# A change to a kernel

A Trainium2 kernel in raw Bass. Each change is traced through the code before it is run; then its result is given, and at the end why.

## The inputs

The reference program's inputs, by name, type and shape:

~~~text
x: float32 [1250, 1024]
src: int32 [41250]
dst: int32 [41250]
edge_weight: float32 [41250]
L0_gnn_bias: float32 [1024]
L0_mix_W_qkv: float32 [1024, 3072]
L0_mix_qn_w: float32 [1024]
L0_mix_kn_w: float32 [1024]
L0_mix_W_out: float32 [1024, 1024]
L0_mix_b_out: float32 [1024]
L0_ffn_norm_scale: float32 [1024]
L0_ffn_gate_w: float32 [1024, 8]
L0_ffn_gate_b: float32 [8]
L0_ffn_mlp1_w: float32 [8, 1024, 512]
L0_ffn_mlp1_b: float32 [8, 512]
L0_ffn_mlp2_w: float32 [8, 256, 1024]
L0_ffn_mlp2_b: float32 [8, 1024]
~~~

## The kernel

This version passes the check below. Parts that the changes do not touch are left out, as marked.

~~~python
from contextlib import ExitStack
import concourse.bass as bass
from concourse import mybir
F32 = mybir.dt.float32
F16 = mybir.dt.float16
I32 = mybir.dt.int32
U32 = mybir.dt.uint32
ALU = mybir.AluOpType
ACT = mybir.ActivationFunctionType
AX = mybir.AxisListType
ENG = mybir.EngineType
P = 128
N, D = 1250, 1024
TT = 125
NT = N // TT
KT = D // P
# ... lines 17 to 19 left out
E, HID = 8, 256
# ... lines 21 to 29 left out
STEPS = (GROUPS + 2) * G
# ... lines 31 to 33 left out
AW = 2 * TT
# ... lines 35 to 37 left out
BLOCKS = (2 * N + E * (P - 1)) // P
SLOTS = BLOCKS * P
# ... lines 40 to 44 left out
A_AT = 40000
B_AT = A_AT + 65536
C_AT = B_AT + 32768
S_AT = C_AT + 32768
TOP = 212800
def build_gps_layer(nc, x, src, dst, edge_weight, gnn_bias, w_qkv, qn_w, kn_w, w_flat, b_out,
                    norm_scale, gate_w, gate_b, mlp1_b, mlp2_b, out):
    scratch = lambda name, shape, dt: nc.dram_tensor(name, shape, dt, kind="Internal").ap()
# ... lines 53 to 55 left out
    base_dram = scratch("base_dram", [N, D], F32)
    y_dram = scratch("y_dram", [SLOTS, D], F32)
    with ExitStack() as ctx:
        arena = ctx.enter_context(nc.sbuf_tensor("arena", [P, TOP // 4], F32))
        bank = [ctx.enter_context(nc.psum_tensor(f"bank{b}", [P, 512], F32)) for b in range(8)]
        sem = lambda name: ctx.enter_context(nc.semaphore(name))
        def view(at, shape, dt=F32):
            size = 2 if dt == F16 else 4
            n = 1
            for s in shape:
                n *= s
            assert at % 4 == 0 and at + n * size <= TOP, (at, shape)
            v = arena[:, at // 4:at // 4 + -(-n * size // 4)]
            if dt != F32:
                v = v.bitcast(dt)
            v = v[:, 0:n]
            if len(shape) == 2:
                v = v.rearrange("p (a b) -> p a b", a=shape[0])
            if len(shape) == 3:
                v = v.rearrange("p (a b c) -> p a b c", a=shape[0], b=shape[1])
            return v
        class Place:
            def __init__(self, at, end):
                self.at, self.end = at, end
            def __call__(self, shape, dt=F32):
                n = 2 if dt == F16 else 4
                for s in shape:
                    n *= s
                v = view(self.at, shape, dt)
                self.at += -(-n // 32) * 32
                assert self.at <= self.end, (self.at, self.end)
                return v
        S = Place(S_AT, TOP)
# ... lines 89 to 99 left out
        table_at = S.at
# ... lines 101 to 118 left out
        C = Place(C_AT, S_AT)
# ... lines 120 to 133 left out
        xs = [B([D]) for _ in range(2)]
        xn = [B([D]) for _ in range(2)]
        B.at = b_work
        knw = B([D])
        kw = B([512])
        kt_ = [B([D], F16) for _ in range(2)]
        vt_ = [B([PAIRS, 130], F16) for _ in range(2)]
        junk = B([512], F16)
        B.at = b_work
        u32 = [B([GW]) for _ in range(2)]
        usq = [B([GW]) for _ in range(2)]
# ... lines 145 to 147 left out
        wo = view(B_AT, [2, KT, D], F16)
        acc_part = view(table_at, [2, WINDOWS // 8, 8 * P], F16)
        T = Place(table_at, TOP)
        xm = [T([D]) for _ in range(2)]
        xn2 = T([D])
        tm = [T([D]) for _ in range(2)]
# ... lines 154 to 159 stand in the diff
        arena16 = arena[:, :].bitcast(F16)
        C = Place(C_AT, S_AT)
        bias = C([3 * BIAS])
        T = C
# ... lines 164 to 170 stand in the diff
        rowT = [T2([2, KT, P], F16) for _ in range(2)]
        ysb = [T2([D]) for _ in range(2)]
        R = Place(24576, A_AT)
        oh = [R([NT, E]) for _ in range(2)]
        both = R([NT, E]); rank = R([NT, E]); tot = R([NT, E]); pre = R([NT, E])
        cnt = R([E]); cnt_i = R([E], I32); nblk = R([E]); cum = R([E + 1])
        ge = R([BLOCKS, E - 1]); moved = R([BLOCKS, E - 1]); moves = R([2, E - 1])
        e_iota = R([NT, E]); b_iota = R([BLOCKS]); expf = R([BLOCKS]); expf2 = R([BLOCKS]); offf = R([2, BLOCKS])
        slot_f = R([2 * NT]); slot_i = R([2 * NT], I32); tok_of = R([BLOCKS], I32)
        slot_p = R([2, 2 * NT], I32); slot_pf = R([2, 2 * NT])
# ... lines 181 to 188 stand in the diff
        xt_psum = sem("xt_psum"); xt_hi = sem("xt_hi"); xt_done = sem("xt_done")
        stage_in = [sem(f"stage_in{h}") for h in range(2)]
        part_hi = sem("part_hi"); part_lo = [sem(f"part_lo{h}") for h in range(2)]; wkv_scaled = sem("wkv_scaled"); piece_scaled = sem("piece_scaled"); piece_done = sem("piece_done"); last_done = sem("last_done")
        part_out = [sem(f"part_out{h}") for h in range(2)]
# ... lines 193 to 220 left out
        w_slot_in = sem("w_slot_in"); expert_ready = sem("expert_ready")
        row_in = [sem(f"row_in{h}") for h in range(2)]; idx_ready = sem("idx_ready")
        rt_psum = sem("rt_psum"); rt_hi = sem("rt_hi"); rt_done = sem("rt_done")
        h_mm = sem("h_mm"); h_evac = sem("h_evac"); glu_ready = sem("glu_ready"); sg_ready = sem("sg_ready")
# ... lines 225 to 233 stand in the diff
                self.eng, self.s, self.base, self.n = eng, s, 0, 0
            def done(self, ins):
                self.n += 1
                ins.then_inc(self.s, 1)
                self.eng.wait_ge(self.s, self.base + self.n)
            def enter(self, i, per):
                self.start = self.base + self.n if not hasattr(self, "start") else self.start
                self.base, self.n, self.per = self.start + i * per, 0, per
            def leave(self, iters):
                assert self.n == self.per, (self.n, self.per)
                self.base, self.n = self.start + iters * self.per, 0
                del self.start
        def apart(eng):
            eng.sem_inc(passed, 1)
        def tok(i, n=TT):
            return bass.ds(i * TT, n)
        x_rows = x.rearrange("(i p) d -> i p d", p=TT)
        out_rows = out.rearrange("(i p) d -> i p d", p=TT)
        t_rows = t_dram.rearrange("(i p) d -> i p d", p=TT)
        base_rows = base_dram.rearrange("(i p) d -> i p d", p=TT)
        wkv_rows = w_qkv.rearrange("(k p) c -> k p c", p=P)
        def tile_dma(eng, to, frm, s):
            for a, b in ((0, 112), (112, TT)):
                eng.dma_start(to[a:b], frm[a:b]).then_inc(s, 16)
# ... lines 258 to 261 left out
        def _(sp):
# ... lines 263 to 274 left out
            def load_wkv(m, h, seen=None):
                if seen is not None:
                    sp.wait_ge(part_lo[h], seen)
                sp.dma_start(stage[h], wkv_rows[bass.ds(m, 1), :, D:3 * D].rearrange("o p c -> (o p) c")).then_inc(stage_in[h], 16)
# ... lines 279 to 290 left out
            def ask(m, h):
# ... lines 292 to 295 left out
                sp.dma_start(stage[h], w_flat[bass.ds(m, 1)].rearrange("o p c -> (o p) c")).then_inc(stage_in[h], 16)
            def store(m, h, last=False):
                sp.wait_ge(*((last_done, h + 1) if last else (piece_done, m + 1)))
                for hl in range(2):
                    sp.dma_start(split_dram[hl, bass.ds(m, 1)].rearrange("o p c -> (o p) c"), part[h][:, hl, :]).then_inc(part_out[h], 16)
# ... lines 301 to 316 left out
            def load_wq(t, h):
                for hl in range(2):
                    sp.dma_start(wq[h][:, hl, :, :], split_dram[hl, bass.ds(t, 1), :, h * D:(h + 1) * D].rearrange("o p (k c) -> (o p) k c", c=P)).then_inc(wq_in[h], 16)
# ... lines 320 to 337 left out
            def load_wo(half):
                for hl in range(2):
                    for m in range(N_PIECE_O):
                        sp.dma_start(wo[:, hl, 2 * m:2 * m + 2, half * 512:half * 512 + 512],
                                     split_dram[hl, N_PIECE_Q + m].rearrange("p (k c) -> p k c", c=D)[:, :, half * 512:half * 512 + 512]).then_inc(wo_in[half], 16)
# ... lines 343 to 348 left out
            for half in range(2):
# ... lines 350 to 354 left out
                for hl in range(2):
                    sp.dma_start(wg[:, hl, :, half * 512:half * 512 + 512],
                                 wg_dram[hl].rearrange("(k p c) -> p k c", p=P, c=D)[:, :, half * 512:half * 512 + 512]).then_inc(wg_in[half], 16)
# ... lines 358 to 363 left out
            def load_expert(e, s):
                w1, w2 = eslot[e % 3]
                for hl in range(2):
                    for m in range(2):
                        sp.dma_start(w1[:, hl, m * PIECE:(m + 1) * PIECE], split_dram[hl, N_PIECE_Q + N_PIECE_O + 2 * e + m]).then_inc(s, 16)
# ... lines 369 to 374 stand in the diff
                sp.wait_ge(base_ready, i + 1)
                tile_dma(sp, row_of(base_rows, i), xm[h], base_out[h])
            with sp.Fori(0, NT // 2 - 1) as t:
                for h in range(2):
                    store_mixed(2 * t + h, h)
                    sp.wait_ge(base_out[h], 32 * (t + 1))
                    tile_dma(sp, xm[h], row_of(x_rows, 2 * t + h + 2), xm_in[h])
            sp.wait_ge(at_done, START + AT_UNITS)
# ... lines 383 to 385 left out
            def load_bias(e, s):
                at = e % 3 * BIAS
                sp.dma_start(bias[:, at:at + 2 * HID], mlp1_b[e * 2 * HID:(e + 1) * 2 * HID].partition_broadcast(P)).then_inc(s, 16)
                sp.dma_start(bias[:, at + 2 * HID:at + BIAS], mlp2_b[e * D:(e + 1) * D].partition_broadcast(P)).then_inc(s, 16)
            sp.wait_ge(mix_mm, 2 * NT)
            load_bias(0, w_slot_in)
            sp.wait_ge(w_slot_in, 128)
            sp.sem_inc(expert_ready, 1)
# ... lines 394 to 399 stand in the diff
            for e in (1, 2):
                load_expert(e, w_slot_in)
# ... lines 402 to 409 stand in the diff
                sp.wait_ge(y_ready, START + done)
                load_expert(e, w_slot_in)
# ... lines 412 to 422 stand in the diff
            for s in (q_split, at_done):
                pool.sem_inc(s, START)
            pool.memset(dst_i[:, 2, :], 2047).then_inc(pool_step, 1)
            pool.memset(src_i[:, 2, :], 0).then_inc(pool_step, 1)
# ... lines 427 to 435 left out
            pool.affine_select(out=upper, in_=upper, pattern=[[1, P]], compare_op=ALU.is_gt, fill=0.0,
# ... lines 437 to 446 left out
            with pool.Fori(0, KT // 2) as t:
                pool.wait_ge(part_hi, 2 * t + 2)
                pool.tensor_tensor(wkv[:, 1, bass.ds(2 * t + 1, 1), :].rearrange("p o c -> p (o c)"), stage[1],
                                   wkv[:, 0, bass.ds(2 * t + 1, 1), :].rearrange("p o c -> p (o c)"), ALU.subtract).then_inc(part_lo[1], 1)
            pool.wait_ge(table_done, 1)
            pool.memset(w_acc, 0.0).then_inc(acc_zero, 1)
            def piece_lo(t, h, a=0, b=PIECE):
                if a == 0:
                    pool.wait_ge(part_hi, KT + 2 * t + h + 1)
                ins = pool.tensor_tensor(part[h][:, 1, a:b], stage[h][:, a:b], part[h][:, 0, a:b], ALU.subtract)
                if b == PIECE:
                    ins.then_inc(piece_done, 1)
# ... lines 459 to 466 left out
            pool.wait_ge(kv_used, START + NT)
# ... lines 468 to 474 left out
            def q_lo(t, pieces=True):
                for u in range(6):
                    h, g = divmod(u, 3)
                    a, n = GRP[g]
                    pool.wait_ge(q_evac, START + 6 * t + u + 1)
                    pool.tensor_tensor(ut[:, 1, bass.ds(2 * t + h, 1), a:a + n].rearrange("p o n -> p (o n)"),
                                       u32[u % 2][:, 0:n],
                                       ut[:, 0, bass.ds(2 * t + h, 1), a:a + n].rearrange("p o n -> p (o n)"),
                                       ALU.subtract).then_inc(q_split, 1)
                    pool.tensor_tensor(qss[:, g, 0:n], qss[:, g, 0:n], usq[u % 2][:, 0:n], ALU.add).then_inc(q_split, 1)
                    pool.wait_ge(q_split, START + 2 * (6 * t + u) + 2)
                    if pieces and g > 0:
                        piece_lo(12 + t, h, (g - 1) * PIECE // 2, g * PIECE // 2)
            with pool.Fori(0, KT // 2 - 1) as t:
                q_lo(t)
            q_lo(KT // 2 - 1, pieces=False)
            def attend_lo(j, g, unit):
                pool.wait_ge(at_hi, unit + 1)
                pool.tensor_tensor(ut[:, 1, j, bass.ds(g * AW, AW)], att[j % 2], ut[:, 0, j, bass.ds(g * AW, AW)],
                                   ALU.subtract).then_inc(at_done, 1)
            for j in range(PAIRS):
                attend_lo(j, 0, j)
# ... lines 497 to 502 stand in the diff
            def mix_out(i, h):
                pool.wait_ge(xn2_ready, i + 1)
                pool.tensor_tensor(xm[h][0:TT], xm[h][0:TT], xn2[0:TT], ALU.add).then_inc(base_ready, 1)
            mix_in(0, 0, 0)
            mix_in(1, 1, 0)
            with pool.Fori(0, NT // 2 - 1) as t:
# ... lines 509 to 516 left out
            for tile_, pattern, mult in ((e_iota, [[0, NT], [1, E]], 0), (b_iota, [[1, BLOCKS]], 0),
                                         (place_iota, [[1, P]], 0), (token_f, [[TT, NT]], 1)):
                pool.iota(tile_, pattern, base=0, channel_multiplier=mult,
                          allow_small_or_imprecise_dtypes=True).then_inc(route_iota, 1)
            for e in range(E - 1):
                for c, at in enumerate(([o // 2 for o in slot_off], [0, BIAS, 2 * BIAS])):
                    pool.memset(moves[:, c, e:e + 1], float(at[(e + 1) % 3] - at[e % 3])).then_inc(route_iota, 1)
            pool.wait_ge(tokens_ready, 1)
            pool.wait_ge(t_whole, 1)
            def gather(b, s):
                pool.tensor_copy(row_idx[s], tok_of[:, bass.ds(b, 1)]).then_inc(idx_ready, 1)
                pool.wait_ge(idx_ready, b + 1)
                apart(pool)
                pool.indirect_dma_start(out=rows[s], out_offset=None, in_=t_dram,
# ... lines 531 to 552 stand in the diff
                pe.sem_inc(s, START)
            pe.wait_ge(consts, 11)
            pe.wait_ge(table_step, 1)
            rows_of = [P, P, LAST_ROWS]
            for r in range(3):
                for q in range(r):
                    pe.matmul(bank[0][:, r:r + 1], ones[0:rows_of[q], :], n_win[0:rows_of[q], q:q + 1], start=(q == 0), stop=False)
                mm = pe.matmul(bank[0][:, r:r + 1], upper[0:rows_of[r], :], n_win[0:rows_of[r], r:r + 1], start=(r == 0), stop=True)
            mm.then_inc(table_mm, 1)
            pe.wait_ge(table_step, 2)
            def table_column(c):
                for r in range(3):
                    n = rows_of[r]
                    lhs, rhs = (ones[0:n, :], win_pick) if c == 3 else ((key_c, lo_c, ew)[c][0:n, r, :], pick)
                    mm = pe.matmul(bank[4 + c][:, 0:STEPS], lhs, rhs[0:n, r, :], start=(r == 0), stop=(r == 2))
                mm.then_inc(table_mm, 1)
            def xt_tile(i, h):
                pe.wait_ge(xn_ready, i + 1)
                pe.wait_ge(xt_done, i + 1)
                for k in range(KT):
                    mm = pe.transpose(bank[2 * h + k // 4][:, (k % 4) * TT:(k % 4 + 1) * TT], xn[h][0:TT, k * P:(k + 1) * P], ident[0:TT, 0:TT])
                mm.then_inc(xt_psum, 1)
# ... lines 575 to 589 left out
            def kv_unit(i, b, c0):
                for k in range(KT):
                    for n, (l, r) in enumerate(((0, 0), (0, 1), (1, 0))):
                        mm = pe.matmul(bank[b][0:TT, :], xt[:, l, k, tok(i)], wkv[:, r, k, c0:c0 + 512],
                                       start=(k == 0 and n == 0), stop=(k == KT - 1 and n == 2))
                mm.then_inc(kv_mm, 1)
            def kv_sums():
                for p in range(PAIRS):
                    for l, r in ((0, 0), (0, 1), (1, 0)):
                        mm = pe.matmul(bank[3 + p // 3][:, (p % 3) * 130:(p % 3) * 130 + 129], kt_[l][0:TT, p * P:(p + 1) * P],
                                       vt_[r][0:TT, p, 0:129], start=False, stop=False, skip_group_check=True)
                mm.then_inc(kv_used, 1)
            def steps(n, h):
                pe.wait_ge(hot_ready, n + 1)
                pe.wait_ge(acc_done, START + G * n)
                for j in range(G):
                    o = bank[6 + j // 4][:, (j % 4) * P:(j % 4 + 1) * P]
                    pe.matmul(o, one_hot[h][:, 1, :, j], one_hot[h][:, 0, :, j], start=True, stop=False)
                    mm = pe.matmul(o, one_hot[h][:, 2, :, j], one_hot[h][:, 0, :, j], start=False, stop=True)
                    if j % 4 == 3:
                        mm.then_inc(step_mm, 1)
# ... lines 611 to 629 left out
            def q_units(t, groups):
                for u in range(6):
# ... lines 632 to 635 left out
                    pe.wait_ge(q_evac, START + 6 * t + max(u - 2, 0))
                    for k in range(KT):
                        for c, (l, r) in enumerate(((0, 0), (1, 0), (0, 1))):
                            mm = pe.matmul(bank[u % 3][:, 0:n], wq[h][:, l, k, :], xt[:, r, k, a:a + n],
                                           start=(k == 0 and c == 0), stop=(k == KT - 1 and c == 2))
                    mm.then_inc(q_mm, 1)
# ... lines 642 to 646 left out
            pe.wait_ge(q_split, START + 6 * KT)
            pe.wait_ge(q_evac, START + 3 * KT)
# ... lines 649 to 651 left out
            def attend_unit(j, g, unit):
                o = bank[2 + j % 2]
                pe.wait_ge(at_f, START + (max(unit - 1, 0) if isinstance(unit, int) else unit - 1))
                for at, w in ((0, kvb), (256, ksb)):
                    for c, (l, r) in enumerate(((0, 0), (1, 0), (0, 1))):
                        mm = pe.matmul(o[:, at:at + AW], w[l][:, j, :], ut[:, r, j, bass.ds(g * AW, AW)], start=(c == 0), stop=(c == 2))
                mm.then_inc(at_mm, 1)
# ... lines 659 to 661 left out
            def mix_tile(i, h, t, attend=True):
                if h == 0:
                    pe.wait_ge(at_done, START + PAIRS * (t + 1))
                for half in range(2):
# ... lines 666 to 668 left out
                    for m, (a_, w_) in enumerate(((ut, wo), (xt, wg))):
# ... lines 670 to 674 left out
                        for k in range(KT):
                            for c, (l, r) in enumerate(((0, 0), (0, 1), (1, 0))):
                                mm = pe.matmul(bank[half][0:TT, :], a_[:, l, k, tok(i)], w_[:, r, k, c0:c0 + 512],
                                               start=(m == 0 and k == 0 and c == 0), stop=(m == 1 and k == KT - 1 and c == 2))
                        if m == 1:
                            mm.then_inc(mix_mm, 1)
            def gate_tile(i, h):
                pe.wait_ge(t_ready, i + 1)
                for k in range(KT):
                    mm = pe.transpose(bank[4 + k // 4][:, (k % 4) * TT:(k % 4 + 1) * TT], tm[h][0:TT, k * P:(k + 1) * P], ident[0:TT, 0:TT])
                mm.then_inc(tt_psum, 1)
            def gate_logits(i):
                pe.wait_ge(tt_done, i + 1)
                pe.wait_ge(gate_done, START + i)
                for k in range(KT):
                    for c, (l, r) in enumerate(((0, 0), (0, 1), (1, 0))):
                        mm = pe.matmul(bank[6][0:TT, 0:E], tt[:, l, k, :], gate_hl[:, r, k * E:(k + 1) * E],
                                       start=(k == 0 and c == 0), stop=(k == KT - 1 and c == 2))
                mm.then_inc(gate_mm, 1)
# ... lines 694 to 697 left out
            with pe.Fori(1, NT // 2 - 1) as t:
# ... lines 699 to 711 left out
            pe.wait_ge(route_mm, 1)
            pe.matmul(bank[0][0:TT, 0:NT * E], upper[0:TT, 0:TT], both[0:TT].rearrange("p a b -> p (a b)"), start=True, stop=True)
            pe.matmul(bank[1][:, 0:NT * E], ones[0:TT, :], both[0:TT].rearrange("p a b -> p (a b)"), start=True, stop=True).then_inc(route_mm, 1)
            pe.wait_ge(slots_ready, 1)
# ... lines 716 to 721 stand in the diff
                    mm = pe.transpose(bank[2 + 2 * s + k // 4][:, (k % 4) * P:(k % 4 + 1) * P], rows[s][:, k * P:(k + 1) * P], ident)
                mm.then_inc(rt_psum, 1)
            def up(b, s, off, half):
                if half == 0:
                    pe.wait_ge(rt_done, b + 1)
                    pe.wait_ge(h_evac, b)
                for k in range(4 * half, 4 * half + 4):
                    for c, (l, r) in enumerate(((0, 0), (0, 1), (1, 0))):
                        mm = pe.matmul(bank[6][:, :], rowT[s][:, l, k, :], arena16[:, bass.ds(off + (r * KT + k) * 512, 512)],
                                       start=(k == 0 and c == 0), stop=(k == KT - 1 and c == 2))
                if half == 1:
                    mm.then_inc(h_mm, 1)
            def act_T(b):
                pe.wait_ge(act_ready, b + 1)
                for k in range(2):
                    mm = pe.transpose(bank[7][:, k * P:(k + 1) * P], act[:, k * P:(k + 1) * P], ident)
                mm.then_inc(at_psum, 1)
            def down(b):
                off = pe.value_load(blk_i[0:1, bass.ds(b, 1)], min_val=0, max_val=TOP // 2 - 12288)
                pe.wait_ge(a_done, b + 1)
                pe.wait_ge(y_ready, START + b)
                for half in range(2):
                    for k in range(2):
                        for c, (l, r) in enumerate(((0, 0), (0, 1), (1, 0))):
                            mm = pe.matmul(bank[half][:, :], actT[:, l, k, :], arena16[:, bass.ds(off + 8192 + r * 2048 + k * D + half * 512, 512)],
                                           start=(k == 0 and c == 0), stop=(k == 1 and c == 2))
                mm.then_inc(y_mm, 1)
# ... lines 749 to 771 left out
        def _(act_e):
            a_ = act_e
            st = Steps(a_, act_step)
            for s in (q_evac, y_out[0], y_out[1]):
                a_.sem_inc(s, START)
# ... lines 777 to 833 left out
            a_.wait_ge(kv_used, START + NT)
            a_.wait_ge(kvb_zero, 4)
            for p in range(PAIRS):
                for r0 in (0, 64):
                    c0 = (p % 3) * 130 + r0
                    ins = a_.activation(kvb[0][r0:r0 + 64, p, r0:r0 + 64], bank[3 + p // 3][r0:r0 + 64, c0:c0 + 64], ACT.Copy, scale=2.0 ** -12)
            ins.then_inc(kvf_hi, 1)
# ... lines 841 to 843 left out
            def acc_part_hi(k):
                a_.activation(acc_part[:, 0, k, :], w_acc[:, k * D:(k + 1) * D], ACT.Copy).then_inc(acc_hi, 1)
            def q_turn(t, last=False):
                for u in range(6):
# ... lines 848 to 850 left out
                    a_.wait_ge(q_split, START + 2 * (6 * t + max(u - 1, 0)))
# ... lines 852 to 854 left out
                    a_.activation(u32[u % 2][:, 0:n], bank[u % 3][:, 0:n], ACT.Relu, scale=qnw[:, bass.ds(2 * t + h, 1)]).then_inc(q_evac, 1)
# ... lines 856 to 867 left out
            for g in range(3):
                a_.wait_ge(eps_mm, g + 1)
                a_.activation(eps_row[:, GRP[g][0]:sum(GRP[g])], bank[g][:, 0:GRP[g][1]], ACT.Sqrt, bias=eps_den, scale=64e-12 / D).then_inc(eps_ready, 1)
            def attend_hi(j, g, unit):
                a_.wait_ge(at_f, START + unit + 1)
                apart(a_)
                a_.activation(ut[:, 0, j, bass.ds(g * AW, AW)], att[j % 2], ACT.Copy).then_inc(at_hi, 1)
# ... lines 875 to 879 left out
            def tt_copy(i):
                a_.wait_ge(tt_psum, i + 1)
                a_.wait_ge(gate_mm, START + i)
# ... lines 883 to 906 left out
            def row_hi(b, s, first=False):
                a_.wait_ge(rt_psum, b + 1)
# ... lines 909 to 916 left out
            def sigmoid(b):
                a_.wait_ge(glu_ready, b + 1)
                a_.wait_ge(act_ready, b)
                a_.activation(sg, glu, ACT.Sigmoid, scale=1.702).then_inc(sg_ready, 1)
# ... lines 921 to 926 stand in the diff
            row_hi(2, 0)
            act_hi(0)
            sigmoid(1)
            with a_.Fori(0, (BLOCKS - 3) // 2) as t:
# ... lines 931 to 936 left out
            act_hi(BLOCKS - 2)
            store_y(BLOCKS - 3, (BLOCKS - 3) % 2)
            sigmoid(BLOCKS - 1)
            act_hi(BLOCKS - 1)
            store_y(BLOCKS - 2, (BLOCKS - 2) % 2)
            store_y(BLOCKS - 1, (BLOCKS - 1) % 2)
        @block.vector
        def _(v):
            st = Steps(v, dve_step)
            v.sem_inc(xt_done, 2)
            for s in (at_f, gate_done, y_ready, acc_done):
                v.sem_inc(s, START)
            v.wait_ge(consts, 11)
            v.wait_ge(table_in, 16 * 9)
            flat = lambda a: a.rearrange("p a b -> p (a b)")
# ... lines 952 to 959 left out
            for c, col in ((0, 0), (1, P - 1)):
                ins = v.tensor_scalar(ends_i[:, :, c], dst_i[:, :, col], 4, None, ALU.logical_shift_right)
# ... lines 962 to 964 left out
            v.scalar_tensor_tensor(n_win, w_last, 1.0, w_first, ALU.add, ALU.subtract).then_inc(table_step, 1)
# ... lines 966 to 969 left out
            for r in range(3):
                st.done(v.tensor_scalar(pick[:, r, :], step_iota, first[:, r:r + 1], None, ALU.is_ge))
                st.done(v.scalar_tensor_tensor(pick[:, r, :], step_iota, past[:, r:r + 1], pick[:, r, :], ALU.is_lt, ALU.mult))
                ins = v.scalar_tensor_tensor(win_pick[:, r, :], step_iota, shift[:, r:r + 1], pick[:, r, :], ALU.add, ALU.mult)
            ins.then_inc(table_step, 1)
            def read_table():
# ... lines 976 to 982 left out
                v.tensor_scalar(win_at, win_f, float(P), None, ALU.mult).then_inc(table_done, 1)
# ... lines 984 to 990 left out
            def norm(i, h):
                v.wait_ge(sd_ready, i + 1)
                st.done(v.reciprocal(ln_rs[0:TT, h, :], ln_sd[0:TT, h, :]))
                v.tensor_scalar(xn[h][0:TT], xs[h][0:TT], ln_mv[0:TT, h, 0:1], ln_rs[0:TT, h, :], ALU.subtract, ALU.mult).then_inc(xn_ready, 1)
            def xt_lo(i, h):
                for b in range(2):
                    v.wait_ge(xt_hi, 2 * i + b + 1)
                    ins = v.tensor_tensor(xt[:, 1, 4 * b:4 * b + 4, tok(i)], bank[2 * h + b][:, 0:4 * TT].rearrange("p (k n) -> p k n", n=TT),
                                          xt[:, 0, 4 * b:4 * b + 4, tok(i)], ALU.subtract)
                ins.then_inc(xt_done, 1)
            def wkv_lo(m, h):
                v.wait_ge(part_hi, m + 1)
                v.scalar_tensor_tensor(wkv[:, 1, bass.ds(m, 1), :].rearrange("p o c -> p (o c)"), stage[h], SW,
                                       wkv[:, 0, bass.ds(m, 1), :].rearrange("p o c -> p (o c)"), ALU.mult, ALU.subtract).then_inc(part_lo[0], 1)
# ... lines 1005 to 1022 left out
            def make(n, s, k):
# ... lines 1024 to 1026 left out
                elif k == 1:
                    v.wait_ge(hot_ready, n)
                    v.tensor_tensor(key_hot, col_iota, cols(key16), ALU.is_equal).then_inc(hot_key, 1)
# ... lines 1030 to 1034 left out
            def accumulate(n, s):
                _, at = nc.values_load_multi_w_load_instructions(
                    win_at[0:1, bass.ds(n * G, G)], engines=(ENG.DVE,), min_val=0, max_val=(WINDOWS - 1) * P,
                    skip_runtime_bounds_check_because="the table clips windows to WINDOWS - 1")
                for j in range(G):
                    v.wait_ge(step_mm, 2 * n + j // 4 + 1)
                    v.wait_ge(acc_done, START + G * n + j)
# ... lines 1042 to 1085 left out
            for b in range(3):
                n = min(3, PAIRS - 3 * b)
                ins = v.tensor_scalar(ksf[:, 3 * b:3 * b + n], bank[3 + b][:, 0:390].rearrange("p (a b) -> p a b", b=130)[:, 0:n, P], 2.0 ** -12, None, ALU.mult)
            st.done(ins)
            for p in range(PAIRS):
                ins = v.tensor_scalar(ksb[0][:, p, :], head_mask, ksf[:, p:p + 1], None, ALU.mult)
            st.done(ins)
            for p in range(PAIRS):
                ins = v.scalar_tensor_tensor(ksb[1][:, p, :], head_mask, ksf[:, p:p + 1], ksb[0][:, p, :], ALU.mult, ALU.subtract)
# ... lines 1095 to 1120 left out
            def add_half(i, h, half):
# ... lines 1122 to 1124 left out
                v.scalar_tensor_tensor(xm[h][0:TT, c], bank[half][0:TT, :], 1.0 / (SX * SW), xm[h][0:TT, c], ALU.mult, ALU.add).then_inc(x1_half, 1)
            def mix_norm(i, t, h):
# ... lines 1127 to 1135 left out
                v.tensor_scalar(xn2[0:TT], xm[h][0:TT], ln_mv[0:TT, h, 0:1], ln_rs[0:TT, h, :], ALU.subtract, ALU.mult).then_inc(xn2_ready, 1)
# ... lines 1137 to 1141 left out
            def tt_lo(i):
                for b in range(2):
                    v.wait_ge(tt_hi, 2 * i + b + 1)
                    ins = v.tensor_tensor(tt[:, 1, 4 * b:4 * b + 4, :], bank[4 + b][:, 0:4 * TT].rearrange("p (k n) -> p k n", n=TT),
                                          tt[:, 0, 4 * b:4 * b + 4, :], ALU.subtract)
                ins.then_inc(tt_done, 1)
            def gate(i):
                v.wait_ge(gate_mm, START + i + 1)
                v.scalar_tensor_tensor(logits[0:TT, bass.ds(i, 1), :].rearrange("p a b -> p (a b)"), bank[6][0:TT, 0:E], 1.0 / (ST * SW), gate_bias[0:TT],
                                       ALU.mult, ALU.add).then_inc(gate_done, 1)
# ... lines 1152 to 1177 left out
            v.wait_ge(gate_done, START + NT)
            v.wait_ge(route_iota, 4 + 2 * (E - 1))
            for i in range(NT):
                ins = v.max(top_v[0:TT, i, :], logits[0:TT, i, :])
            st.done(ins)
            for i in range(NT):
                ins = v.max_index(top_i[0:TT, i, :], top_v[0:TT, i, :], logits[0:TT, i, :])
            st.done(ins)
            v.tensor_tensor(pe_[0:TT], top_v[0:TT, :, 1], top_v[0:TT, :, 0], ALU.subtract).then_inc(route_exp, 1)
            st.done(v.tensor_copy(flat(idx_f[0:TT]), flat(top_i[0:TT])))
            for c in range(2):
                ins = v.tensor_tensor(oh[c][0:TT], e_iota[0:TT], idx_f[0:TT, :, c:c + 1].to_broadcast([TT, NT, E]), ALU.is_equal)
            st.done(ins)
            v.tensor_tensor(flat(both[0:TT]), flat(oh[0][0:TT]), flat(oh[1][0:TT]), ALU.add).then_inc(route_mm, 1)
# ... lines 1192 to 1216 left out
            st.done(v.scalar_tensor_tensor(rank[0:TT], cum[0:TT, 0:E].unsqueeze(1).to_broadcast([TT, NT, E]), float(P), rank[0:TT], ALU.mult, ALU.add))
            for c in range(2):
                st.done(v.tensor_tensor(flat(oh[c][0:TT]), flat(oh[c][0:TT]), flat(rank[0:TT]), ALU.mult))
                ins = v.tensor_reduce(slot_f[0:TT, c * NT:(c + 1) * NT], oh[c][0:TT], AX.X, ALU.add)
            st.done(ins)
            st.done(v.tensor_copy(slot_i[0:TT], slot_f[0:TT]))
            v.tensor_scalar(slot_p[0:TT, 0, :], slot_i[0:TT], P - 1, None, ALU.bitwise_and)
            st.done(v.tensor_scalar(slot_p[0:TT, 1, :], slot_i[0:TT], 7, None, ALU.logical_shift_right))
            st.done(v.tensor_copy(flat(slot_pf[0:TT]), flat(slot_p[0:TT])))
            v.tensor_tensor(place_hot[0:TT], place_iota[0:TT].unsqueeze(1).to_broadcast([TT, 2 * NT, P]),
                            slot_pf[0:TT, 0, :].unsqueeze(2).to_broadcast([TT, 2 * NT, P]), ALU.is_equal)
            st.done(v.tensor_tensor(block_hot[0:TT], b_iota[0:TT].unsqueeze(1).to_broadcast([TT, 2 * NT, BLOCKS]),
                                    slot_pf[0:TT, 1, :].unsqueeze(2).to_broadcast([TT, 2 * NT, BLOCKS]), ALU.is_equal))
            for c in range(2):
                ins = v.tensor_tensor(block_token[0:TT, c * NT:(c + 1) * NT], block_hot[0:TT, c * NT:(c + 1) * NT],
                                      token_f[0:TT].unsqueeze(2).to_broadcast([TT, NT, BLOCKS]), ALU.mult)
            ins.then_inc(slots_ready, 1)
            v.wait_ge(token_mm, 1)
            v.tensor_copy(tok_of, bank[4][:, 0:BLOCKS]).then_inc(tokens_ready, 1)
            v.wait_ge(pexp_in, 1)
# ... lines 1237 to 1242 stand in the diff
                    ins = v.tensor_tensor(rowT[s][:, 1, 4 * q:4 * q + 4, :], bank[2 + 2 * s + q][:, :].rearrange("p (k n) -> p k n", n=P),
                                          rowT[s][:, 0, 4 * q:4 * q + 4, :], ALU.subtract)
                ins.then_inc(rt_done, 1)
            def swiglu(b):
                at = v.value_load(bias_i[0:1, bass.ds(b, 1)], min_val=0, max_val=2 * BIAS)
                v.wait_ge(h_mm, b + 1)
                v.scalar_tensor_tensor(hb, bank[6][:, :], 1.0 / (ST * SW), bias[:, bass.ds(at, 2 * HID)], ALU.mult, ALU.add).then_inc(h_evac, 1)
                v.wait_ge(h_evac, b + 1)
                pairs = hb.rearrange("p (j c) -> p j c", c=2)
                v.tensor_scalar(glu, pairs[:, :, 0], 7.0, None, ALU.min).then_inc(glu_ready, 1)
                st.done(v.tensor_scalar(lin, pairs[:, :, 1], -7.0, 7.0, ALU.max, ALU.min))
                st.done(v.scalar_tensor_tensor(lin, lin, 1.0, glu, ALU.add, ALU.mult))
                v.wait_ge(sg_ready, b + 1)
                v.wait_ge(at_psum, b)
                v.scalar_tensor_tensor(act, lin, SX, sg, ALU.mult, ALU.mult).then_inc(act_ready, 1)
            def act_lo(b):
                v.wait_ge(a_hi, b + 1)
                v.tensor_tensor(actT[:, 1, :, :], bank[7][:, 0:2 * P].rearrange("p (k n) -> p k n", n=P), actT[:, 0, :, :], ALU.subtract).then_inc(a_done, 1)
# ... lines 1261 to 1297 stand in the diff
    import concourse.bacc as bacc
    from concourse.bass_utils import run_bass_kernel_spmd
    a = {k: np.ascontiguousarray(v) for k, v in inputs.items()}
    w_qkv = a["L0_mix_W_qkv"]
    wq = w_qkv[:, 0:D].reshape(KT, P, KT, P).transpose(2, 1, 0, 3)
    wq = wq.reshape(KT // 2, 2, P, D).transpose(0, 2, 1, 3).reshape(N_PIECE_Q, P, PIECE)
    wo = a["L0_mix_W_out"].reshape(N_PIECE_O, 2, P, D).transpose(0, 2, 1, 3).reshape(N_PIECE_O, P, PIECE)
    w1 = a["L0_ffn_mlp1_w"].reshape(E, 2, 4, P, 2 * HID).transpose(0, 1, 3, 2, 4).reshape(N_PIECE_1, P, PIECE)
    w2 = a["L0_ffn_mlp2_w"].reshape(E, 2, P, D).transpose(0, 2, 1, 3).reshape(N_PIECE_2, P, PIECE)
    arrays = {
        "x": a["x"], "src": a["src"], "dst": a["dst"], "edge_weight": a["edge_weight"],
        "gnn_bias": a["L0_gnn_bias"], "w_qkv": w_qkv,
        "qn_w": np.ascontiguousarray(a["L0_mix_qn_w"].reshape(KT, P).T), "kn_w": a["L0_mix_kn_w"],
# ... lines 1311 to 1321 left out
~~~

## The check

Each version is built for the chip and then run in the instruction-level simulator with its race detector on. The run must end, and the outputs must be finite and agree with the reference within bounds. A version can fail by a data race, a semaphore race, a deadlock, NaN or inf, wrong values, a read of memory that it has not written, or a refusal by the build. The simulator fills memory that was never written with NaN and refuses most reads of bytes that still belong to an earlier tile.

## Change 1, to the kernel above

~~~diff
--- before.py
+++ after.py
@@ -154,6 +154,7 @@
         tt = T([2, KT, TT], F16)
         bias_b = T([D]); scale_b = T([D])
         gate_f = T([KT * E])
+        zero_row = T([D // 2])
         wg = view(C_AT, [2, KT, D], F16)
         slot_off = [A_AT + 40000, XNT_AT, B_AT]
         eslot = [(view(o, [2, KT * 512], F16), view(o + 16384, [2, 2 * D], F16)) for o in slot_off]
@@ -164,7 +165,9 @@
         hb = T([2 * HID]); glu = T([HID]); lin = T([HID]); sg = T([HID]); act = T([HID])
         actT = T([2, 2, P], F16)
         blk_i = T([BLOCKS], I32); bias_i = T([BLOCKS], I32); exp_i = T([BLOCKS], I32); base_i = T([E + 1], I32)
-        cb = [view(A_AT + i * 4 * D, [D]) for i in range(NT - 1)] + [C([D])]
+        A = Place(A_AT, A_AT + 40000)
+        base_rows_of = [A([D]) for _ in range(2)]; first_rows = [A([D]) for _ in range(2)]
+        out_idx = [A([1], I32) for _ in range(2)]; other_idx = [A([1], I32) for _ in range(2)]
         T2 = Place(table_at, TOP)
         rows = [T2([D]) for _ in range(2)]
         row_idx = [T2([1], I32) for _ in range(2)]
@@ -181,8 +184,12 @@
         place_iota = R([P]); token_f = R([NT])
         place_hot = R([2 * NT, P], F16); block_token = R([2 * NT, BLOCKS], F16); block_hot = R([2 * NT, BLOCKS])
         prob = R([2, NT]); pe_ = R([NT]); pden = R([NT]); idx_f = R([NT, E])
-        T3 = Place(table_at, TOP)
-        cy = [[T3([D]) for _ in range(2)] for _ in range(4)]
+        W = Place(B_AT + 24576, C_AT)
+        visit_rows = W([2 * NT, 7, BLOCKS], F16)
+        W = Place(A_AT + 20480, A_AT + 40000)
+        visit_v = W([7, 2 * NT]); visit = W([7, BLOCKS]); late = W([2 * NT]); p_hl = W([2, NT], F16)
+        out_of = W([BLOCKS], I32); other_of = W([BLOCKS], I32); p_self = W([BLOCKS]); p_other = W([BLOCKS])
+        no_f = W([2, BLOCKS])
         passed = sem("passed"); edges_in = sem("edges_in"); table_in = sem("table_in"); consts = sem("consts")
         x_in = [sem(f"x_in{h}") for h in range(2)]
         xn_ready = sem("xn_ready"); stat_ready = sem("stat_ready"); sd_ready = sem("sd_ready")
@@ -225,9 +232,9 @@
         act_ready = sem("act_ready"); at_psum = sem("at_psum"); a_hi = sem("a_hi"); a_done = sem("a_done")
         y_mm = sem("y_mm"); y_ready = sem("y_ready")
         y_out = [sem(f"y_out{h}") for h in range(2)]
-        c_in = [sem(f"c_in{h}") for h in range(4)]
-        c_base_in = sem("c_base_in")
-        c_done = sem("c_done"); stored = [sem(f"stored{h}") for h in range(2)]
+        visit_mm = sem("visit_mm"); zero_ready = sem("zero_ready"); y_zero = sem("y_zero"); visit_ready = sem("visit_ready"); first_zero = sem("first_zero")
+        first_in = [sem(f"first_in{h}") for h in range(2)]; index_ready = sem("index_ready")
+        final = sem("final"); stored = [sem(f"stored{h}") for h in range(2)]
         START = 1
         class Steps:
             def __init__(self, eng, s):
@@ -369,6 +376,9 @@
                     sp.dma_start(w2[:, hl, :], split_dram[hl, N_PIECE_Q + N_PIECE_O + N_PIECE_1 + e]).then_inc(s, 16)
             tile_dma(sp, xm[0], x_rows[0], xm_in[0])
             tile_dma(sp, xm[1], x_rows[1], xm_in[1])
+            sp.wait_ge(zero_ready, 1)
+            sp.dma_start(y_dram.rearrange("(p b) (k c) -> p (b k) c", p=P, c=D // 2),
+                         zero_row.unsqueeze(1).to_broadcast([P, 2 * BLOCKS, D // 2])).then_inc(y_zero, 16)
             def store_mixed(i, h):
                 sp.wait_ge(t_ready, i + 1)
                 tile_dma(sp, row_of(t_rows, i), tm[h], t_out[h])
@@ -394,6 +404,7 @@
             for h in range(2):
                 sp.wait_ge(base_out[h], 16 * NT)
                 sp.wait_ge(t_out[h], 16 * NT)
+            sp.wait_ge(y_zero, 16)
             sp.sem_inc(t_whole, 1)
             sp.wait_ge(gate_done, START + NT)
             sp.wait_ge(row_in[1], 16)
@@ -402,8 +413,6 @@
                 load_bias(e, w_slot_in)
                 sp.wait_ge(w_slot_in, 128 * (e + 1))
                 sp.sem_inc(expert_ready, 1)
-            for i in range(NT):
-                tile_dma(sp, cb[i], base_rows[i], c_base_in)
             sp.wait_ge(count_in, 1)
             for e in range(3, E):
                 done = sp.value_load(base_i[0:1, e - 2:e - 1], min_val=1, max_val=BLOCKS)
@@ -412,11 +421,6 @@
                 load_bias(e, w_slot_in)
                 sp.wait_ge(w_slot_in, 128 * (e + 1))
                 sp.sem_inc(expert_ready, 1)
-            for i in range(NT):
-                sp.wait_ge(c_done, i + 1)
-                tile_dma(sp, out_rows[i], cb[i], stored[i % 2])
-            for h in range(2):
-                sp.wait_ge(stored[h], 16 * NT)
         @block.gpsimd
         def _(pool):
             st = Steps(pool, pool_step)
@@ -497,6 +501,7 @@
             pool.wait_ge(mixc_in, 80)
             pool.tensor_tensor(bias_b, bias_b, tm[1], ALU.add).then_inc(mixc_ready, 1)
             pool.wait_ge(mixc_ready, 1)
+            pool.memset(zero_row, 0.0).then_inc(zero_ready, 1)
             def mix_in(i, h, t):
                 pool.wait_ge(xm_in[h], 32 * (t + 1))
                 pool.tensor_tensor(xm[h][0:TT], xm[h][0:TT], bias_b[0:TT], ALU.add).then_inc(xb_ready, 1)
@@ -531,22 +536,53 @@
                                         in_offset=bass.IndirectOffsetOnAxis(ap=row_idx[s], axis=0)).then_inc(row_in[s], 16)
             gather(0, 0)
             gather(1, 1)
-            with pool.Fori(0, (BLOCKS - 3) // 2) as t:
-                for h in range(2):
-                    pool.wait_ge(rt_psum, 2 * t + h + 1)
-                    gather(2 * t + h + 2, h)
-            pool.wait_ge(rt_psum, BLOCKS - 2)
-            gather(BLOCKS - 1, (BLOCKS - 1) % 2)
+            for h in range(2):
+                pool.memset(base_rows_of[h], 0.0).then_inc(first_zero, 1)
+                pool.memset(first_rows[h], 0.0).then_inc(first_zero, 1)
+            pool.wait_ge(first_zero, 4)
+            pool.wait_ge(visit_ready, 2)
+            def gather_first(b, s, q):
+                pool.tensor_copy(out_idx[s], out_of[:, bass.ds(b, 1)]).then_inc(index_ready, 1)
+                pool.tensor_copy(other_idx[s], other_of[:, bass.ds(b, 1)]).then_inc(index_ready, 1)
+                pool.wait_ge(index_ready, 2 * b + 2)
+                if not isinstance(b, int) or b >= 1:
+                    pool.wait_ge(y_out[1 - s], START + 16 * (q + s))
+                apart(pool)
+                pool.indirect_dma_start(out=base_rows_of[s], out_offset=None, in_=base_dram,
+                                        in_offset=bass.IndirectOffsetOnAxis(ap=out_idx[s], axis=0),
+                                        bounds_check=N - 1, oob_is_err=False).then_inc(first_in[s], 16)
+                pool.indirect_dma_start(out=first_rows[s], out_offset=None, in_=y_dram,
+                                        in_offset=bass.IndirectOffsetOnAxis(ap=other_idx[s], axis=0),
+                                        bounds_check=SLOTS - 1, oob_is_err=False).then_inc(first_in[s], 16)
+            def scatter_final(b, s):
+                pool.wait_ge(final, b + 1)
+                apart(pool)
+                pool.indirect_dma_start(out=out, out_offset=bass.IndirectOffsetOnAxis(ap=out_idx[s], axis=0), in_=ysb[s],
+                                        in_offset=None, bounds_check=N - 1, oob_is_err=False).then_inc(stored[s], 16)
+            pool.wait_ge(rt_psum, 1)
+            gather(2, 0)
+            gather_first(0, 0, 0)
+            pool.wait_ge(rt_psum, 2)
+            gather(3, 1)
+            gather_first(1, 1, 0)
+            with pool.Fori(0, (BLOCKS - 5) // 2) as t:
+                for h in range(2):
+                    pool.wait_ge(rt_psum, 2 * t + h + 3)
+                    gather(2 * t + h + 4, h)
+                    scatter_final(2 * t + h, h)
+                    pool.wait_ge(stored[h], 16 * (t + 1))
+                    gather_first(2 * t + h + 2, h, t + 1)
+            for b in range(BLOCKS - 5, BLOCKS):
+                s = b % 2
+                if b + 4 < BLOCKS:
+                    pool.wait_ge(rt_psum, b + 3)
+                    gather(b + 4, s)
+                scatter_final(b, s)
+                pool.wait_ge(stored[s], 16 * (b // 2 + 1))
+                if b + 2 < BLOCKS:
+                    gather_first(b + 2, s, b // 2 + 1)
             for h in range(2):
                 pool.wait_ge(y_out[h], START + 16 * ((BLOCKS + 1 - h) // 2))
-            pool.wait_ge(y_ready, START + BLOCKS)
-            for i in range(NT):
-                if i >= 4:
-                    pool.wait_ge(c_done, i - 3)
-                for c in range(2):
-                    pool.indirect_dma_start(
-                        out=cy[i % 4][c][0:TT], out_offset=None, in_=y_dram,
-                        in_offset=bass.IndirectOffsetOnAxis(ap=slot_i[0:TT, c * NT + i:c * NT + i + 1], axis=0)).then_inc(c_in[i % 4], 16)
         @block.tensor
         def _(pe):
             for s in (kv_used, gate_mm):
@@ -716,6 +752,10 @@
             for u in range(2 * NT):
                 mm = pe.matmul(bank[4][:, 0:BLOCKS], place_hot[0:TT, u, :], block_token[0:TT, u, :], start=(u == 0), stop=(u == 2 * NT - 1))
             mm.then_inc(token_mm, 1)
+            pe.wait_ge(visit_ready, 1)
+            for u in range(2 * NT):
+                mm = pe.matmul(bank[7][:, 0:7 * BLOCKS], place_hot[0:TT, u, :], visit_rows[0:TT, u].rearrange("p a b -> p (a b)"), start=(u == 0), stop=(u == 2 * NT - 1))
+            mm.then_inc(visit_mm, 1)
             def row_T(b, s, q):
                 pe.wait_ge(row_in[s], 16 * (q + 1))
                 for k in range(KT):
@@ -921,6 +961,7 @@
             def store_y(b, s):
                 a_.wait_ge(y_ready, START + b + 1)
                 a_.dma_start(y_dram[bass.ds(b * P, P), :], ysb[s]).then_inc(y_out[s], 16)
+            a_.wait_ge(y_zero, 16)
             row_hi(0, 0, first=True)
             row_hi(1, 1, first=True)
             sigmoid(0)
@@ -1237,6 +1278,32 @@
             st.done(v.tensor_scalar(pden[0:TT], pe_[0:TT], 1.0, None, ALU.add))
             st.done(v.reciprocal(prob[0:TT, 0, :], pden[0:TT]))
             st.done(v.tensor_tensor(prob[0:TT, 1, :], pe_[0:TT], prob[0:TT, 0, :], ALU.mult))
+            for c in range(2):
+                own, other = slice(c * NT, (c + 1) * NT), slice((1 - c) * NT, (2 - c) * NT)
+                v.tensor_tensor(late[0:TT, own], slot_f[0:TT, own], slot_f[0:TT, other], ALU.is_gt)
+                st.done(v.tensor_copy(p_hl[0:TT, c], prob[0:TT, c]))
+            for c in range(2):
+                own, other = slice(c * NT, (c + 1) * NT), slice((1 - c) * NT, (2 - c) * NT)
+                v.scalar_tensor_tensor(visit_v[0:TT, 0, own], token_f[0:TT], 1.0, late[0:TT, own], ALU.add, ALU.mult)
+                v.scalar_tensor_tensor(visit_v[0:TT, 1, own], slot_pf[0:TT, 1, other], 1.0, late[0:TT, own], ALU.add, ALU.mult)
+                v.tensor_tensor(visit_v[0:TT, 2, own], slot_pf[0:TT, 0, other], late[0:TT, own], ALU.mult)
+                for k, of in ((3, c), (5, 1 - c)):
+                    v.tensor_copy(visit_v[0:TT, k, own], p_hl[0:TT, of])
+                    ins = v.tensor_tensor(visit_v[0:TT, k + 1, own], prob[0:TT, of], p_hl[0:TT, of], ALU.subtract)
+            st.done(ins)
+            for k in range(7):
+                ins = v.tensor_tensor(visit_rows[0:TT, :, k, :], block_hot[0:TT], visit_v[0:TT, k, :].unsqueeze(2).to_broadcast([TT, 2 * NT, BLOCKS]), ALU.mult)
+            ins.then_inc(visit_ready, 1)
+            def read_visits():
+                v.wait_ge(visit_mm, 1)
+                st.done(v.tensor_copy(flat(visit), bank[7][:, 0:7 * BLOCKS]))
+                for c in range(2):
+                    ins = v.tensor_scalar(no_f[:, c, :], visit[:, c, :], 0.0, 65536.0, ALU.is_equal, ALU.mult)
+                v.tensor_tensor(p_self, visit[:, 3, :], visit[:, 4, :], ALU.add)
+                v.tensor_tensor(p_other, visit[:, 5, :], visit[:, 6, :], ALU.add)
+                st.done(v.scalar_tensor_tensor(visit[:, 2, :], visit[:, 1, :], float(P), visit[:, 2, :], ALU.mult, ALU.add))
+                v.scalar_tensor_tensor(out_of, visit[:, 0, :], -1.0, no_f[:, 0, :], ALU.add, ALU.add)
+                v.scalar_tensor_tensor(other_of, visit[:, 2, :], -float(P), no_f[:, 1, :], ALU.add, ALU.add).then_inc(visit_ready, 1)
             def row_lo(b, s):
                 for q in range(2):
                     v.wait_ge(rt_hi, 2 * b + q + 1)
@@ -1261,37 +1328,48 @@
             def evac_y(b, s, q):
                 at = v.value_load(bias_i[0:1, bass.ds(b, 1)], min_val=0, max_val=2 * BIAS)
                 v.wait_ge(y_mm, b + 1)
-                v.wait_ge(y_out[s], START + 16 * q)
+                if not isinstance(b, int) or b >= 2:
+                    v.wait_ge(stored[s], 16 * q)
                 for half in range(2):
                     ins = v.scalar_tensor_tensor(ysb[s][:, half * 512:half * 512 + 512], bank[half][:, :], 1.0 / (SX * SW),
                                                  bias[:, bass.ds(at + 2 * HID + half * 512, 512)], ALU.mult, ALU.add)
                 ins.then_inc(y_ready, 1)
+            def finish(b, s, q):
+                v.wait_ge(first_in[s], 32 * (q + 1))
+                st.done(v.scalar_tensor_tensor(base_rows_of[s], first_rows[s], p_other[:, bass.ds(b, 1)], base_rows_of[s], ALU.mult, ALU.add))
+                v.wait_ge(y_out[s], START + 16 * (q + 1))
+                v.scalar_tensor_tensor(ysb[s], ysb[s], p_self[:, bass.ds(b, 1)], base_rows_of[s], ALU.mult, ALU.add).then_inc(final, 1)
             row_lo(0, 0)
             row_lo(1, 1)
+            read_visits()
             swiglu(0)
-            with v.Fori(0, (BLOCKS - 3) // 2) as t:
-                st.enter(t, 4)
+            for b in (1, 2):
+                row_lo(b + 1, (b + 1) % 2)
+                act_lo(b - 1)
+                swiglu(b)
+                evac_y(b - 1, (b - 1) % 2, 0)
+            finish(0, 0, 0)
+            with v.Fori(1, (BLOCKS - 3) // 2) as t:
+                st.enter(t - 1, 6)
                 for h in range(2):
                     b = 2 * t + h + 1
                     row_lo(b + 1, h)
                     act_lo(b - 1)
                     swiglu(b)
                     evac_y(b - 1, h, t)
-            st.leave((BLOCKS - 3) // 2)
+                    finish(b - 2, 1 - h, t + h - 1)
+            st.leave((BLOCKS - 3) // 2 - 1)
             for b in range(BLOCKS - 2, BLOCKS):
                 if b + 1 < BLOCKS:
                     row_lo(b + 1, (b + 1) % 2)
                 act_lo(b - 1)
                 swiglu(b)
                 evac_y(b - 1, (b - 1) % 2, (b - 1) // 2)
+                finish(b - 2, b % 2, (b - 2) // 2)
             act_lo(BLOCKS - 1)
             evac_y(BLOCKS - 1, (BLOCKS - 1) % 2, (BLOCKS - 1) // 2)
-            v.wait_ge(c_base_in, 32 * NT)
-            for i in range(NT):
-                v.wait_ge(c_in[i % 4], 32 * (i // 4 + 1))
-                o = cb[i][0:TT]
-                st.done(v.scalar_tensor_tensor(o, cy[i % 4][0][0:TT], prob[0:TT, 0, i:i + 1], o, ALU.mult, ALU.add))
-                v.scalar_tensor_tensor(o, cy[i % 4][1][0:TT], prob[0:TT, 1, i:i + 1], o, ALU.mult, ALU.add).then_inc(c_done, 1)
+            finish(BLOCKS - 2, (BLOCKS - 2) % 2, (BLOCKS - 2) // 2)
+            finish(BLOCKS - 1, (BLOCKS - 1) % 2, (BLOCKS - 1) // 2)
 _OUT = (N, D)
 def kernel(**inputs):
     import numpy as np
~~~

### Trace

1. The diff, in order.
 - `zero_row = T([D // 2])`: 2048 bytes more in the mixing area.
 - `cb` goes. `base_rows_of`, `first_rows`, `out_idx` and `other_idx` come at A_AT.
 - `T3`/`cy` go. `visit_rows` sits at B_AT+24576, and `visit_v` to `no_f` at A_AT+20480.
 - `c_in`, `c_base_in` and `c_done` go. `visit_mm`, `zero_ready`, `y_zero`, `visit_ready`, `first_zero`, `first_in`, `index_ready` and `final` come.
 - SP: zero fill of `y_dram`, a `y_zero` wait before `t_whole`, and the final combination's loads and stores removed.
 - Pool: memset of `zero_row`; new loop with `gather_first` and `scatter_final`.
 - PE: 20 matmuls into bank 7. ACT: wait on `y_zero`.
 - Vector: visit table, `read_visits`, `stored` waits in `evac_y`, `finish`, new loop bounds and 6 steps per trip.

2. Sizes. BLOCKS = 3516 // 128 = 27, SLOTS = 3456, NT = 10. A: 4 x 4096 + 4 x 32 = 16512 bytes, below 20480. The second `W` area: 576 + 768 + 96 + 64 + 4 x 128 + 224 = 2240, inside 19520. `visit_rows`: 20 x 7 x 27 x 2 = 7560, padded to 7584. Its span is B_AT+24576 to C_AT, 8192 bytes. The expert slot at B_AT ends at 16384 + 8192 = 24576, so they touch without overlap. T grows from 32928 to 34976 bytes above `table_at`. S before `table_at` is left out, so the total cannot be formed.

3. Do old users of these bytes linger? The A_AT and B_AT areas held operands of the mix matmuls. Vector writes there only after `gate_done` START+10, and PE issues those gate matmuls after the mix. Pool's memsets of `base_rows_of` follow `tokens_ready`, which follows the same wait. `zero_row` ends at offset 34976 while T2 ends at 24640, so the DMA source is not reused by T2. `acc_part` could overlap it; the waits around its readers are left out.

4. Zero fill. Pool increments `zero_ready` after `mixc_ready`, before its `xm_in` waits, so SP's wait there forms no cycle in the printed lines. The view is [128, 54, 512] on both sides; 54 runs on 8 partitions is 432 descriptors per engine, far below 65,535. SP waits `y_zero` 16 before `t_whole`, and ACT waits it before `store_y`. Fill against store and fill against gather are both ordered.

5. Visit table values. token+1 ≤ 1250, block+1 ≤ 27 and place ≤ 127 are exact in fp16; each probability goes as high plus low. `place_hot` times `block_hot` names one slot, so each sum has at most one nonzero term. An empty visit gives 0 - 1 + 65536 = 65535, above N-1. An absent other gives -128 + 65536 = 65408, above 3455. A present other gives (block+1)*128 + place - 128. `no_f[:, 1]` is taken from `visit[:, 1]` before `visit[:, 2]` changes. These values come out right.

6. Same-engine reads. The Trainium skill (VectorE page) says the DRAIN does not make a read-after-write safe. `late` is closed by `st.done` of a later instruction on a FIFO engine and `p_hl` by its own `st.done`; `visit_v` by `st.done(ins)`; `no_f` and `p_self` by the `st.done` on `visit[:, 2]`. `out_of` goes to Pool under `visit_ready` 2, incremented by the instruction after it.

7. Bank 7. 7 x 27 = 189 columns, below 512. PE waits `visit_ready` 1, Vector reads after `visit_mm`, and `act_T(0)` waits `act_ready` 1 from `swiglu(0)`, issued after `read_visits`. No engines meet in that bank.

8. Vector trips. Blocks 1 and 2 stand outside, then `finish(0,0,0)`. t = 1: b = 3 gives finish(1, 1, 0), b = 4 gives finish(2, 0, 1). t = 6: b = 13 gives finish(11, 1, 5). t = 11: b = 24 gives finish(22, 0, 11). The tail does 23, 24, 25, 26. Steps: (2 + 1) x 2 = 6; trips 11, and `leave` gets 12 - 1 = 11.

9. Pool trips. The loop runs t = 0 to 10, blocks 0 to 21; the tail 22 to 26. Gathers: 4 to 25 in the loop, 26 at b = 22 behind `rt_psum` 25. At b = 26 the `stored[0]` wait is 16 x 14 = 224, matching 14 even blocks.

10. Can it deadlock? `evac_y(b-1)` waits `stored` of block b-3, whose `finish` ran one Vector turn earlier. Pool reaches that scatter after gather(b+1), which needs only block b-1 transposed. `gather_first(b-2)` waits for the store of b-3, whose evacuation is in Vector turn b-2. ACT's loop body is left out; its prologue and tail suggest row_hi(b+2), then store_y(b-1). row_hi(b+2) needs gather(b+2), behind `gather_first(b-1)`, which needs store b-2, one ACT turn earlier. No cycle follows.

11. Semaphore mixing. Could `y_out[s]` for block b+2 rise while Pool still waits for b? Its evacuation needs `stored` of b, and Pool scatters b only after `gather_first(b+1)` passed that wait. `first_in[s]` refills only after `final`. `stored` is awaited by Pool after each scatter, so writes to `out` are serial.

12. `ysb[s]`: `finish` rewrites it after `y_out` START+16(q+1), so the store has read it. `evac_y` overwrites it after `stored`, so the scatter has read it.

13. Are the gathered `y_dram` rows landed? `late` means the other slot is lower, and two experts never share a block, so it lies before b. For b = 1 the wait is `y_out[0]` ≥ 17, block 0. For b = 2 it is `y_out[1]` ≥ 17, block 1, with block 0 covered through `final`. Rows actually used are ordered. But `in_=y_dram` names the whole tensor, and `store_y(b)` may be in flight. The addressed rows are disjoint; a detector counting the whole source would object.

14. Skipped rows. `first_zero` 4 precedes the first gathers, so they hold zeros and later finite leftovers; their scatter index is 65535 and they are dropped. Every token has exactly one late slot, so `out` is fully written.

15. Forecast. The riskiest new access is `first_rows` gathered from `y_dram` beside running stores; `pool.wait_ge(y_out[1 - s], START + 16 * (q + s))` closes it for the rows named. The remaining doubts are whole-tensor accounting of that gather and the unseen space before `table_at`. A pass is the likelier result.

Verdict before the run: it passes the check (chance of passing: 66 in 100).

### Result

The version passed the check.

## Why change 1 passed

A near version produced NaN or inf:

~~~text
NonfiniteError: y_dram has 52224 nan elements, 100% of the runs that the gather moves
~~~

From that version to this one (the hunks that bear on the fault; 5 others are left out):

~~~diff
--- before.py
+++ after.py
@@ -376,4 +377,7 @@
             tile_dma(sp, xm[0], x_rows[0], xm_in[0])
             tile_dma(sp, xm[1], x_rows[1], xm_in[1])
+            sp.wait_ge(zero_ready, 1)
+            sp.dma_start(y_dram.rearrange("(p b) (k c) -> p (b k) c", p=P, c=D // 2),
+                         zero_row.unsqueeze(1).to_broadcast([P, 2 * BLOCKS, D // 2])).then_inc(y_zero, 16)
             def store_mixed(i, h):
                 sp.wait_ge(t_ready, i + 1)
@@ -749,5 +755,5 @@
             pe.wait_ge(visit_ready, 1)
             for u in range(2 * NT):
-                mm = pe.matmul(bank[5][:, 0:7 * BLOCKS], place_hot[0:TT, u, :], visit_rows[0:TT, u].rearrange("p a b -> p (a b)"), start=(u == 0), stop=(u == 2 * NT - 1))
+                mm = pe.matmul(bank[7][:, 0:7 * BLOCKS], place_hot[0:TT, u, :], visit_rows[0:TT, u].rearrange("p a b -> p (a b)"), start=(u == 0), stop=(u == 2 * NT - 1))
             mm.then_inc(visit_mm, 1)
             def row_T(b, s, q):
@@ -1290,5 +1297,5 @@
             def read_visits():
                 v.wait_ge(visit_mm, 1)
-                st.done(v.tensor_copy(flat(visit), bank[5][:, 0:7 * BLOCKS]))
+                st.done(v.tensor_copy(flat(visit), bank[7][:, 0:7 * BLOCKS]))
                 for c in range(2):
                     ins = v.tensor_scalar(no_f[:, c, :], visit[:, c, :], 0.0, 65536.0, ALU.is_equal, ALU.mult)
~~~

The easiest place to break is the bank that holds the visit table until Vector copies it. Here PE writes `bank[7][:, 0:7 * BLOCKS]`, 189 columns, and `read_visits` copies it after `visit_mm`. The only later writer of bank 7 in the printed lines, `act_T(0)`, waits `act_ready` 1, which `swiglu(0)` gives after `read_visits`.

The near version used bank 5. `row_T` of block 1 transposes into `bank[2 + 2 * s + k // 4]`, banks 4 and 5, and follows the visit matmuls on PE. Vector runs `row_lo(1, 1)`, which needs those transposes, before `read_visits`. The table was therefore overwritten in order, with nothing for a race detector to object to, and token data became `other_of`.

The message fits: 52224 / 1024 = 51 rows, all NaN. Correct indices would name only rows already stored, and for block 0 none at all. That block 0's gather raised it is likely; the message does not name it.

The zero fill also differs. It removes NaN from unwritten rows but could not correct overwritten indices. Each of the two edits alone: not run. The fill is ordered before the stores by `y_zero`. The deciding rule comes from the code: a bank's contents must be read before the next writer of their columns.

The trace in hindsight. The forecast was right. Step 7 decided it: 7 x 27 = 189 columns in bank 7, with `act_T(0)` held behind `read_visits`. Steps 4, 11 and 13 closed the fill, the store waits and the gathered rows. Step 10 used the left-out ACT loop body, inferring its order from prologue and tail. Step 13's "two experts never share a block" rests on left-out routing lines. Steps 2 and 3 left open the space before `table_at` and the waits of `acc_part` readers. The pass settles that the build accepts the layout, and that the detector did not object in this run to `first_rows` gathering from `y_dram` beside stores. It settles nothing about the chip.

To carry over. When a result is added to a PSUM bank in a pipelined kernel, list every later writer of that bank and check that the reader comes before it. In-order overwriting on PE, as in the near version, raises no race and can surface elsewhere, here as NaN rows fetched through ruined indices.
